# A change to a kernel

A Trainium2 kernel in raw Bass. Each change is traced through the code before it is run; then its result is given, and at the end why.

## The inputs

The reference program's inputs, by name, type and shape:

~~~text
x: float32 [1250, 1024]
src: int32 [20000]
dst: int32 [20000]
L0_gnn_W: float32 [1024, 1024]
L0_gnn_b: float32 [1024]
L0_mix_Wq: float32 [1024, 1024]
L0_mix_bq: float32 [1024]
L0_mix_Wk: float32 [1024, 1024]
L0_mix_bk: float32 [1024]
L0_mix_Wv: float32 [1024, 1024]
L0_mix_bv: float32 [1024]
L0_mix_Wo: float32 [1024, 1024]
L0_mix_bo: float32 [1024]
L0_mix_P: float32 [16, 64, 64]
L0_ffn_Wg: float32 [8, 1024, 128]
L0_ffn_Wu: float32 [8, 1024, 128]
L0_ffn_Wd: float32 [8, 128, 1024]
L0_ffn_Wr: float32 [1024, 8]
L0_ffn_temperature: float32 [1]
~~~

## The kernel

This version passes the check below. Parts that the changes do not touch are left out, as marked.

~~~python
from contextlib import ExitStack
import concourse.bass as bass
import numpy as np
from concourse import mybir
F32 = mybir.dt.float32
F32R = mybir.dt.float32r
F16 = mybir.dt.float16
I32 = mybir.dt.int32
ALU = mybir.AluOpType
ACT = mybir.ActivationFunctionType
AX_X = mybir.AxisListType.X
RMAX = bass.bass_isa.ReduceOp.max
P = 128
N = 1250
D = 1024
NT = (N + P - 1) // P
NP = NT * P
KC = D // P
W = D // 2
BANK = 512
HD = 64
E_EDGES = 20000
NCH = (E_EDGES + 4 * P - 1) // (4 * P) * 4
NEXP = 8
# ... lines 25 to 31 left out
NWIN = NP // WIN
SRCG = NP // 4
# ... lines 34 to 56 left out
    for hf in range(2):
# ... lines 58 to 68 left out
    for hf in range(2):
# ... lines 70 to 76 left out
OXL = OX + 40960
OW0 = OXL + 40960
OW1 = OW0 + 32768
OH = OW1 + 32768
OS = OH + 40960
OC = OS + 21536
# ... lines 83 to 85 left out
def gps_layer(nc, x, src, dst, wk_nat, wq_nat, pbd, bk_col, bq_col, wv_pan, bv, wh_pan, bh, wo_t, bo,
              wgu_pan, wd_pan, wr_t, temp, out):
    ctx = ExitStack()
    with ctx:
        def at(name, shape, dt, off):
            return nc.alloc_sbuf_tensor_at(name, shape, dt, offset=off)
        def sem(name):
            return ctx.enter_context(nc.semaphore(name))
# ... lines 94 to 104 left out
        m_d = dram("m_d", [2, 2, P, KC, W])
        c_d = dram("c_d", [NT, P, NP])
        x1_d = dram("x1_d", [NT, P, D])
        fb_d = dram("fb_d", [1, D])
        wx_d = dram("wx_d", [NEXP, NP])
        (ident, wr, wrs, zlog, wexp, dis, vscale, tmp_t, flag, degi, lnw, stats0, bqf, ones8) = lay_out((
            ("ident", [P, P], F32), ("wr", [P, KC * NEXP], F32), ("wrs", [P, KC, 2 * NEXP], F32R),
            ("zlog", [P, NT * NEXP], F32), ("wexp", [P, NT * NEXP], F32), ("dis", [P, NT], F32),
            ("vscale", [P, NT], F32), ("tmp_t", [P, 2], F32), ("flag", [P, 1], I32), ("degi", [P, 2], F32),
            ("lnw", [P, 2, 20], F32), ("stats0", [P, NT, 12], F32), ("bqf", [P, KC], F32),
# ... lines 115 to 117 left out
        wH = [at(f"w{k}_hi", [P, KC, W], F32R, (OW0, OW1)[k]) for k in range(2)]
        wL = [at(f"w{k}_lo", [P, KC, W], F32R, (OW0, OW1)[k] + 16384) for k in range(2)]
# ... lines 120 to 124 left out
        fbrow = at("fbrow", [1, D], F32, OH + 4 * 2048)
# ... lines 126 to 130 left out
        xb = at("xb", [P, 3, D], F32, OY)
        xn = at("xn", [P, 2, D], F32, OY + 12288)
# ... lines 133 to 150 left out
        woR = [at(f"woR{p}", [P, D], F32, OH + 8192 * p) for p in range(2)]
        woL = [at(f"woL{p}", [P, D], F32R, OH + 8192 * p) for p in range(2)]
        woH = [at(f"woH{p}", [P, D], F32R, OH + 8192 * p + 4096) for p in range(2)]
# ... lines 154 to 157 left out
        bhb = at("bhb", [P, D], F32, OS + 16896)
        htmp = at("htmp", [P, 2, W], F32, OS + 4096)
        qsetH = [at("qs0H", [P, KC, P], F32R, OS + 8192), at("qs1H", [P, KC, P], F32R, OXL + 20480),
                 at("qs2H", [P, KC, P], F32R, OW0 + 20480)]
        qsetL = [at("qs0L", [P, KC, P], F32R, OS + 12288), at("qs1L", [P, KC, P], F32R, OXL + 24576),
                 at("qs2L", [P, KC, P], F32R, OW0 + 24576)]
        xh = at("xh", [P, 3, W], F32, OXL + 28672)
        bob = [at("bob0", [P, W], F32, OXL + 34816), at("bob1", [P, W], F32, OW0 + 28672)]
        coff = [OX + 20480, OX + 30720, OW0, OW0 + 10240]
# ... lines 167 to 172 stand in the diff
        zTs, route_t, route_s, wT = lay_out((
            ("zTs", [2 * NEXP, NP], F32), ("route_t", [P, 9, NT * NEXP], F32), ("route_s", [P, 2, NT], F32),
            ("wT", [NT * NEXP, P], F32)), OW0, OW0 + 10240)
        r_inh, r_dist, r_zone, r_w, r_fb, r_c, r_eq, r_rank, r_mask = (route_t[:, k, :] for k in range(9))
# ... lines 177 to 181 left out
        hT7 = at("hT7", [P, 2, NP], F32R, OS)
        wB = at("wB", [P, 2, 418], F32, OS + 10240)
        sil = at("sil", [P, 2, 418], F32, OS + 10240 + 3360)
        prd = at("prd", [P, 2, 418], F32, OS + 10240 + 6720)
# ... lines 186 to 201 left out
        def bank(b, n=BANK):
            return ps[:, b * BANK:b * BANK + n]
        def job_bank(name):
            return bank(2 + JOB[name] % 3)
        PAIR = ((0, 1), (5, 6), (2, 3), (4, 7))
        D_BANK = (0, 1, 5, 6, 2, 3, 4, 7)
        in_x = [sem(f"in_x{k}") for k in range(3)]
        in_w = [[sem(f"in_w{k}_{piece}") for piece in range(4)] for k in range(2)]
# ... lines 210 to 219 left out
        m_st = [sem(f"m_st{k}") for k in range(2)]
        in_bh = sem("in_bh")
        in_m = [sem(f"in_m{k}") for k in range(2)]
        in_q = [sem(f"in_q{k}") for k in range(2)]
# ... lines 224 to 229 stand in the diff
        in_gu = [[sem(f"in_gu{k}_{g}") for g in range(2)] for k in range(2)]
        in_d = [sem(f"in_d{k}") for k in range(6)]
        in_o = [sem(f"in_o{k}") for k in range(4)]
        o_st = [sem(f"o_st{k}") for k in range(4)]
        ident_ok = sem("ident_ok")
        consts = sem("consts")
        ln_step = sem("ln_step")
# ... lines 237 to 273 left out
        h_lo = sem("h_lo")
# ... lines 275 to 277 left out
        g_done = sem("g_done")
        g_dr = sem("g_dr")
        a_done = sem("a_done")
        a_dr = sem("a_dr")
        x1s = sem("x1s")
# ... lines 283 to 307 left out
        wrs_ok = sem("wrs_ok")
        pads = sem("pads")
        CONSTS = 14 + 5 + len(set(SHARE))
        EDGE_MIN = 5
# ... lines 312 to 319 stand in the diff
                return eq, name[1] + 1
            return ev, JOBS_DVE[name] + 1
        def made(name):
            return mm_done, JOB[name] + 1
# ... lines 324 to 327 left out
        def _(sp):
# ... lines 329 to 338 left out
            def load_panel(k, source):
                for piece in range(4):
                    cols = slice(piece * 2 * W, (piece + 1) * 2 * W)
                    sp.dma_start(wR[k][:].rearrange("q k n -> q (k n)")[:, cols], source[:, cols])\
                        .then_inc(in_w[k][piece], 16)
# ... lines 344 to 352 left out
            sp.dma_start(bvb[:], bv[:, 0:W].to_broadcast([P, W])).then_inc(in_bv, 16)
            sp.dma_start(wr[:], wr_t).then_inc(in_bias, 16)
            sp.dma_start(tmp_t[:, 0:1], temp.to_broadcast([P, 1])).then_inc(in_bias, 16)
# ... lines 356 to 360 left out
            sp.dma_start(kbb[:], fb_d[:, 0:W].to_broadcast([P, W])).then_inc(in_kb, 16)
# ... lines 362 to 368 left out
            sp.dma_start(bvb[:], bv[:, W:D].to_broadcast([P, W])).then_inc(in_bv, 16)
# ... lines 370 to 375 left out
            sp.dma_start(kbb[:], fb_d[:, W:D].to_broadcast([P, W])).then_inc(in_kb, 16)
# ... lines 377 to 396 left out
            def store_m(g, h):
                k = 2 * g + h
                sp.wait_ge(*drained(("m", g, h)))
                sp.dma_start(m_d[h, 0, :, g, :], mH[:, k % 2, :].bitcast(F32)).then_inc(m_st[k % 2], 16)
                sp.dma_start(m_d[h, 1, :, g, :], mL[:, k % 2, :].bitcast(F32)).then_inc(m_st[k % 2], 16)
# ... lines 402 to 411 left out
            sp.dma_start(bhb[:], bh.to_broadcast([P, D])).then_inc(in_bh, 16)
# ... lines 413 to 426 left out
            sp.wait_ge(*made(("q", 23)))
            load_panel(1, wh_pan[1])
            for p in range(2):
# ... lines 430 to 440 stand in the diff
                    sp.wait_ge(g_done, i - 1)
                cols = slice(t * P, (t + 1) * P)
                sp.dma_start(qsetH[k][:].bitcast(F32), qT_d[0, :, :, cols].rearrange("k q n -> q k n"))\
                  .then_inc(in_q[i % 2], 16)
                sp.dma_start(qsetL[k][:].bitcast(F32), qT_d[1, :, :, cols].rearrange("k q n -> q k n"))\
# ... lines 446 to 452 stand in the diff
                t, k = i % NT, i // NT * 2 + i % 2
                if i >= 2:
                    sp.wait_ge(a_done, i - 1)
                sp.dma_start(cR[k][:], c_d[:, :, t * P:(t + 1) * P].rearrange("c q r -> q c r")).then_inc(in_c[i % 2], 16)
            def load_half(t):
                if t >= 3:
                    sp.wait_ge(x1_st[t % 3], 16 * (t // 3))
                    sp.wait_ge(x1s, t - 2)
                sp.dma_start(xh[:, t % 3, :], x[t][:, 0:W]).then_inc(in_xh[t % 3], 16)
# ... lines 462 to 475 stand in the diff
            def load_gu(e):
                p = e % 2
                if e >= 2:
                    sp.wait_ge(up_mm, 3 * (e - 1))
                for g in range(2):
                    source = wgu_pan[e // 4, g].rearrange("q (k n) -> q k n", n=W)[:, :, e % 4 * P:(e % 4 + 1) * P]
# ... lines 482 to 516 stand in the diff
                    sp.wait_ge(prod_step, 2 * (n - 2) + 1)
                first, last = CHUNKS[c]
                sp.dma_start(wB[:, n % 2, 0:last - first], wx_d[e:e + 1, first:last].to_broadcast([P, last - first]))\
                  .then_inc(in_wb[n % 2], 16)
# ... lines 521 to 534 left out
            def load_o(d):
# ... lines 536 to 538 left out
                sp.dma_start(ob[:, d % 4, :], x1_d[t][:, hf * W:(hf + 1) * W]).then_inc(in_o[d % 4], 16)
            load_d0(1)
            for k in range(3):
                sp.wait_ge(x1_st[k], 16 * (8, 6, 6)[k])
            for d in range(4):
                load_o(d)
            for piece in range(4):
                cols = slice(2 * piece, 2 * piece + 2)
                sp.dma_start(d1R[:, cols, :], wd_pan[1].rearrange("q (k n) -> q k n", n=W)[:, cols, :]).then_inc(in_d[2 + piece], 16)
# ... lines 548 to 556 left out
        def _(pool):
            for m in (ident, id16):
                pool.memset(m[:], 0.0).then_inc(ident_ok, 1)
            pool.wait_ge(ident_ok, 2)
            for m in (ident, id16):
# ... lines 562 to 564 left out
            def panel_lo(k, pieces=range(4)):
                for piece in pieces:
                    kcs = slice(2 * piece, 2 * piece + 2)
                    split[0] += 1
                    pool.wait_ge(pan_hi, split[0])
                    pool.tensor_tensor(wL[k][:, kcs, :], wR[k][:, kcs, :], wH[k][:, kcs, :].bitcast(F32),
                                       ALU.subtract).then_inc(pan_lo, 1)
            panel_lo(0)
            for m, value in ((idq, 0.0), (shifted, 0.0), (acc, 0.0), (qmask, 1.0), (key1, -1.0), (key2, -1.0),
                             (cmin, 1000.0), (cmax, -1.0), (kvF0, 0.0), (ones8, 0.0)):
                pool.memset(m[:], value).then_inc(consts, 1)
# ... lines 576 to 585 left out
            pool.tensor_tensor(idq[:], id16[:].unsqueeze(1).to_broadcast([P, 4, P]),
                               qmask[:].unsqueeze(2).to_broadcast([P, 4, P]), ALU.mult).then_inc(consts, 1)
# ... lines 588 to 607 left out
            for w in range(NWIN):
# ... lines 609 to 611 left out
                pool.tensor_tensor(acc[:], acc[:], cw[:, w % 3, :], ALU.add).then_inc(acc_step, 1)
# ... lines 613 to 637 left out
                if 14 <= j < 18:
                    panel_lo(0, (j - 14,))
            panel_lo(1)
            def add_bias(i):
# ... lines 642 to 648 stand in the diff
                    pool.tensor_tensor(xh[:, t % 3, :], xh[:, t % 3, :], bob[0][:], ALU.add).then_inc(x_in, 1)
            def count_low(i):
                k = i // NT * 2 + i % 2
                pool.wait_ge(c_hi, i + 1)
# ... lines 653 to 672 left out
            def down_low(k):
                lo, raw, hi = ((d0L[0], d0R[0], d0H[0]), (d0L[1], d0R[1], d0H[1]), (d1L, d1R, d1H))[k]
                for piece in range((2, 2, 4)[k]):
                    cols = slice(2 * piece, 2 * piece + 2)
                    pool.wait_ge(d_hi, 2 * k + piece + 1)
# ... lines 678 to 696 left out
        def _(act):
            for piece in range(4):
                cols = slice(piece * 2 * W, (piece + 1) * 2 * W)
                act.dma_start(wR[0][:].rearrange("q k n -> q (k n)")[:, cols], wv_pan[0][:, cols]).then_inc(in_w[0][piece], 16)
# ... lines 701 to 705 left out
            def ln1_sqrt(t):
                act.wait_ge(ln_step, LN_STEPS * t + 4)
                act.activation(lnw[:, t % 2, 15:16], lnw[:, t % 2, 14:15], ACT.Sqrt).then_inc(ln_sqrt, 1)
            def ln1_out(t):
                act.wait_ge(ln_step, LN_STEPS * (t + 1))
                if t >= 2:
                    act.wait_ge(t1_done, 2 * (t - 1))
                act.activation(xn[:, t % 2, :], xb[:, t % 3, :], ACT.Identity, scale=lnw[:, t % 2, 18:19],
                               bias=lnw[:, t % 2, 19:20]).then_inc(xn_done, 1)
# ... lines 715 to 718 left out
            def panel_hi(k, piece, use):
                kcs = slice(2 * piece, 2 * piece + 2)
                act.wait_ge(in_w[k][piece], 16 * use)
                act.activation(wH[k][:, kcs, :], wR[k][:, kcs, :], ACT.Copy).then_inc(pan_hi, 1)
            def fold_high(f, kc):
                name = ("fold", f, kc)
                act.wait_ge(*made(name))
                act.activation(wH[(1, 1, 0, 1)[f]][:, kc, :], job_bank(name), ACT.Copy).then_inc(fold_hi, 1)
# ... lines 727 to 733 left out
            for piece in range(1, 4):
                panel_hi(0, piece, 1)
# ... lines 736 to 742 left out
            act.activation(bqf[:], bank(5, KC), ACT.Copy, scale=1.0 / HD ** 0.5).then_inc(bias_ev, 1)
# ... lines 744 to 760 left out
            def features(hf, t):
                act.wait_ge(*drained(("k", hf, t)))
                act.activation(ktmp[:, t % 2, :], ktmp[:, t % 2, :], ACT.Relu, scale=vscale[:, t:t + 1])\
# ... lines 764 to 776 left out
            def q_feature(j):
# ... lines 778 to 784 left out
                act.activation(qF[c][:, 0:n], job_bank(name)[:, 0:n], ACT.Relu, scale=1.0 / HD ** 0.5,
# ... lines 786 to 824 left out
            def h_high(hf, t):
                act.wait_ge(*drained(("h", hf, t)))
                target = hH0[:, t, :] if hf == 0 else xnH[:, 0:4, t * P:(t + 1) * P]
                source = htmp[:, t % 2, :] if hf == 0 else htmp[:, t % 2, :].rearrange("q (k n) -> q k n", k=4)
                act.activation(target, source, ACT.Copy, scale=dis[:, t:t + 1]).then_inc(h_hi, 1)
# ... lines 830 to 842 left out
            def x2_hi(t, h):
                act.wait_ge(t2_done, 2 * t + h + 1)
                target = (x2H0[:, :, t * P:(t + 1) * P], xnH[:, 4:8, t * P:(t + 1) * P])[h]
                act.activation(target, bank(2 + h).rearrange("q (k n) -> q k n", k=4), ACT.Copy).then_inc(x2h, 1)
            def ln2_sqrt(t):
# ... lines 848 to 856 stand in the diff
                for g in range(2):
                    act.wait_ge(in_gu[p][g], 16 * (e // 2 + 1))
                    act.activation(guH[:, p, g], guR[:, p, g], ACT.Copy).then_inc(gu_hi, 1)
            def down_high(k):
                hi, raw = ((d0H[0], d0R[0]), (d0H[1], d0R[1]), (d1H, d1R))[k]
                for piece in range((2, 2, 4)[k]):
                    cols = slice(2 * piece, 2 * piece + 2)
                    act.wait_ge(in_d[2 + piece if k == 2 else k], 16)
                    act.activation(hi[:, cols, :], raw[:, cols, :], ACT.Copy).then_inc(d_hi, 1)
            count_high(0)
            for i in range(2 * NT):
# ... lines 868 to 882 stand in the diff
                act.wait_ge(a_done, 2 * NT)
                act.activation(zTs[:, first * P:last * P], bank((4, 7, 4)[k])[0:2 * NEXP, 0:(last - first) * P],
                               ACT.Copy).then_inc(z_out, 1)
            z_evac(0)
            z_evac(1)
# ... lines 888 to 893 stand in the diff
                act.wait_ge(gate_mm, n + 1)
                if n >= 2:
                    act.wait_ge(prod_step, 2 * (n - 2) + 2)
                act.activation(sil[:, n % 2, 0:cols], bank(PAIR[n % 4][0], cols), ACT.Silu).then_inc(silu_done, 1)
# ... lines 898 to 903 left out
            act.activation(r_inh, r_c, ACT.Exp, scale=-1.0).then_inc(rt_act, 1)
            act.wait_ge(rt, 6)
            act.activation(r_w, r_dist, ACT.Exp, scale=-1.0 / 0.1).then_inc(rt_act, 1)
            act.activation(r_fb, r_dist, ACT.Exp, scale=-1.0 / 0.3).then_inc(rt_act, 1)
# ... lines 908 to 910 left out
            for n in range(24):
# ... lines 912 to 915 left out
                if c == 2 and e + 2 < NEXP:
                    gu_high(e + 2)
# ... lines 918 to 922 left out
        def _(dve):
# ... lines 924 to 928 left out
            def refine(value, y, t, out_y, step, s):
                dve.tensor_tensor(t, y, y, ALU.mult).then_inc(step, 1)
                dve.wait_ge(step, s + 1)
                dve.tensor_tensor(t, t, value, ALU.mult).then_inc(step, 1)
                dve.wait_ge(step, s + 2)
                dve.tensor_scalar(t, t, -0.5, 1.5, ALU.mult, ALU.add).then_inc(step, 1)
# ... lines 935 to 940 stand in the diff
                dve.bn_stats(st[:, 0:6], xt_[:, 0:W]).then_inc(ln_step, 1)
                dve.bn_stats(st[:, 6:12], xt_[:, W:D]).then_inc(ln_step, 1)
                dve.wait_ge(ln_step, s + 2)
                dve.bn_aggr(st[:, 12:14], st[:, 0:12]).then_inc(ln_step, 1)
                dve.wait_ge(ln_step, s + 3)
                dve.tensor_scalar(st[:, 14:15], st[:, 13:14], EPS, None, ALU.add).then_inc(ln_step, 1)
            def ln1_finish(t):
                st, s = lnw[:, t % 2, :], LN_STEPS * t + 4
                dve.wait_ge(ln_sqrt, t + 1)
                if t >= 2:
# ... lines 951 to 957 stand in the diff
                for h in range(2):
                    dve.wait_ge(xh_done, 2 * t + h + 1)
                    cols = (slice(None), slice(4 * h, 4 * h + 4), slice(t * P, (t + 1) * P))
                    dve.tensor_tensor(xnL[cols], bank(h).rearrange("q (k n) -> q k n", k=4),
                                      xnH[cols].bitcast(F32), ALU.subtract).then_inc(xl_done, 1)
            def v_out(hf, t):
# ... lines 964 to 969 left out
                dve.tensor_tensor(vst[:, t, :], job_bank(name), bvb[:], ALU.add).then_inc(ev, 1)
            def k_out(hf, t):
# ... lines 972 to 977 left out
                dve.tensor_tensor(ktmp[:, t % 2, :], job_bank(name), kbb[:], ALU.add).then_inc(ev, 1)
            def fold_low(f, kc):
                name, w = ("fold", f, kc), (1, 1, 0, 1)[f]
                dve.wait_ge(fold_hi, fold_index(f, kc) + 1)
                dve.tensor_tensor(wL[w][:, kc, :], job_bank(name), wH[w][:, kc, :].bitcast(F32), ALU.subtract)\
                   .then_inc(ev, 1)
            def edges_convert():
# ... lines 985 to 988 left out
                edge(dve.tensor_scalar(dmin[:], d5F[:], 0.0, 1000.0, ALU.is_lt, ALU.mult))
                edge(dve.tensor_tensor(dmin[:], dmin[:], d5F[:], ALU.add))
                assert es[0] == EDGE_MIN
            def edges_keys():
# ... lines 993 to 995 left out
                edge(dve.tensor_scalar(vscale[:], rowid[:], float(N), 1.0 / HD ** 0.5, ALU.is_lt, ALU.mult))
                edge(dve.tensor_scalar(srcG[:], srcF[:], float(SRCG), None, ALU.is_ge))
                for g in (2, 3):
                    edge(dve.scalar_tensor_tensor(out=srcG[:], in0=srcF[:], scalar=float(g * SRCG), in1=srcG[:],
                                                  op0=ALU.is_ge, op1=ALU.add))
                edge(dve.scalar_tensor_tensor(out=key2[:, 0:NCH], in0=srcG[:], scalar=-float(SRCG), in1=srcF[:],
                                              op0=ALU.mult, op1=ALU.add))
                edge(dve.scalar_tensor_tensor(out=key1[:, 0:NCH], in0=srcG[:], scalar=float(WIN), in1=d31F[:],
                                              op0=ALU.mult, op1=ALU.add))
                edge(dve.scalar_tensor_tensor(out=key1[:, 0:NCH], in0=d5F[:], scalar=512.0, in1=key1[:, 0:NCH],
                                              op0=ALU.mult, op1=ALU.add))
# ... lines 1007 to 1011 left out
            def edges_inside(a):
                edge(dve.tensor_scalar(cin[:, a, :], iotaW[:], cmin[:, a:a + 1], None, ALU.is_ge))
                edge(dve.scalar_tensor_tensor(out=cin[:, a, :], in0=iotaW[:], scalar=cmax[:, a:a + 1],
                                              in1=cin[:, a, :], op0=ALU.is_le, op1=ALU.mult))
                for j in range(2):
                    edge(dve.tensor_scalar(cx[:, a, j, :], cin[:, a, :], chunk[:, a, j:j + 1], None, ALU.mult))
# ... lines 1018 to 1022 left out
            def edges_row():
                dve.wait_ge(range_mm, 3)
                edge(dve.tensor_scalar(row4[:, 0, :], bank(5)[0:1, 0:NWIN], 1000.0, float(NCH - 1), ALU.add, ALU.min))
                edge(dve.tensor_tensor(row4[:, 2, :], row4[:, 0, :], share[:], ALU.add))
                edge(dve.scalar_tensor_tensor(out=row4[:, 1, :], in0=row4[:, 2, :], scalar=1.0,
                                              in1=bank(5)[0:1, NWIN:2 * NWIN], op0=ALU.add, op1=ALU.max))
# ... lines 1029 to 1071 left out
            def kv_out(hf):
                target = (kvF0, kvF1)[hf]
# ... lines 1074 to 1076 left out
                for k in range(2):
                    own = slice(k * HD, (k + 1) * HD)
                    dve.tensor_copy(target[own, :, own], bank(5).rearrange("q (g m) -> q g m", g=4)[own, :, own])\
# ... lines 1080 to 1103 left out
            for j in range(24):
# ... lines 1105 to 1108 left out
                if j == 0:
                    for hf in range(2):
                        own = slice(4 * hf, 4 * hf + 4)
# ... lines 1112 to 1118 left out
                if j == 4:
# ... lines 1120 to 1122 left out
                    refine(dtmp[:, 0, :], dtmp[:, 2, :], dtmp[:, 3, :], dis[:], dg, 2)
                    dve.wait_ge(dg_max, 2)
                    dve.tensor_scalar(flag[:], degi[:, 1:2], float(EXACT_COUNT), None, ALU.is_gt).then_inc(dg_max, 1)
            def h_out(hf, t):
# ... lines 1127 to 1130 left out
                dve.tensor_tensor(htmp[:, t % 2, :], job_bank(name), bhb[:, hf * W:(hf + 1) * W], ALU.add)\
                   .then_inc(ev, 1)
            def h_low(hf, t):
# ... lines 1134 to 1136 left out
                else:
                    cols = slice(t * P, (t + 1) * P)
                    low, high = xnL[:, 0:4, cols], xnH[:, 0:4, cols]
                    source = htmp[:, t % 2, :].rearrange("q (k n) -> q k n", k=4)
                dve.scalar_tensor_tensor(out=low, in0=source, scalar=dis[:, t:t + 1], in1=high.bitcast(F32),
                                         op0=ALU.mult, op1=ALU.subtract).then_inc(h_lo, 1)
            dve.wait_ge(in_bh, 16)
            for c in range(3):
                dve.wait_ge(q_st[c], 32 * KC)
            for hf in range(2):
# ... lines 1147 to 1164 stand in the diff
                dve.bn_aggr(st[:, 12:14], stats0[:, t, :]).then_inc(x1s, 1)
                dve.wait_ge(x1s, s + 2)
                dve.tensor_scalar(st[:, 14:15], st[:, 13:14], EPS, None, ALU.add).then_inc(x1s, 1)
                dve.wait_ge(x1_sqrt, t + 1)
                if t >= 2:
# ... lines 1170 to 1176 stand in the diff
                    dve.wait_ge(x2h, 2 * t + h + 1)
                    cols = slice(t * P, (t + 1) * P)
                    low = (x2L0[:, :, cols], xnL[:, 4:8, cols])[h]
# ... lines 1180 to 1192 stand in the diff
                rs[0] += 1
                dve.wait_ge(rt, rs[0])
            def by_tile(m):
                return m.rearrange("q (t e) -> q t e", e=NEXP)
            def spread(m):
                return m.unsqueeze(2).to_broadcast([P, NT, NEXP])
# ... lines 1199 to 1202 left out
            dve.tensor_scalar(zlog[:], bank(7, NT * NEXP), tmp_t[:, 1:2], None, ALU.mult).then_inc(z_step, 1)
# ... lines 1204 to 1206 left out
            route(dve.tensor_scalar(r_inh, r_inh, 1.0, None, ALU.add))
            route(dve.reciprocal(r_inh, r_inh))
            route(dve.tensor_scalar(r_dist, r_inh, CENTER, None, ALU.subtract))
            route(dve.tensor_scalar(r_c, r_inh, -1.0, CENTER, ALU.mult, ALU.add))
            route(dve.tensor_tensor(r_dist, r_dist, r_c, ALU.max))
            route(dve.tensor_scalar(r_zone, zlog[:], ZONE_HIGH, None, ALU.is_le))
            route(dve.scalar_tensor_tensor(out=r_zone, in0=zlog[:], scalar=ZONE_LOW, in1=r_zone, op0=ALU.is_ge,
                                           op1=ALU.mult))
            dve.wait_ge(rt_act, 2)
            route(dve.tensor_tensor(r_w, r_w, r_zone, ALU.mult))
            route(dve.tensor_reduce(r_s, by_tile(r_w), AX_X, ALU.add))
# ... lines 1218 to 1222 left out
            for k in range(2):
                route(dve.tensor_reduce(r_s, by_tile(r_c), AX_X, ALU.max))
                route(dve.tensor_tensor(by_tile(r_eq), by_tile(r_c), spread(r_s), ALU.is_equal))
                route(dve.tensor_tensor(r_eq, r_eq, r_rank, ALU.mult))
                route(dve.tensor_reduce(r_s, by_tile(r_eq), AX_X, ALU.max))
                route(dve.tensor_tensor(by_tile(r_eq), by_tile(r_eq), spread(r_s), ALU.is_equal))
                if k == 0:
                    route(dve.tensor_copy(r_mask, r_eq))
                    route(dve.scalar_tensor_tensor(out=r_c, in0=r_eq, scalar=-2.0, in1=r_c, op0=ALU.mult,
                                                   op1=ALU.add))
            route(dve.tensor_tensor(r_mask, r_mask, r_eq, ALU.add))
            route(dve.tensor_tensor(r_fb, r_fb, r_mask, ALU.mult))
            def normalise(m):
                route(dve.tensor_reduce(r_s, by_tile(m), AX_X, ALU.add))
                route(dve.tensor_scalar(r_s, r_s, 1e-8, None, ALU.max))
                route(dve.reciprocal(r_s, r_s))
                route(dve.tensor_tensor(by_tile(m), by_tile(m), spread(r_s), ALU.mult))
            normalise(r_fb)
            route(dve.tensor_tensor(by_tile(r_fb), by_tile(r_fb), spread(r_none), ALU.mult))
            route(dve.tensor_scalar(r_none, r_none, -1.0, 1.0, ALU.mult, ALU.add))
            route(dve.tensor_tensor(by_tile(r_w), by_tile(r_w), spread(r_none), ALU.mult))
            route(dve.tensor_tensor(r_w, r_w, r_fb, ALU.add))
# ... lines 1245 to 1247 left out
            def product(n):
# ... lines 1249 to 1254 left out
                dve.tensor_tensor(prd[:, n % 2, 0:cols], bank(PAIR[n % 4][1], cols), wB[:, n % 2, 0:cols], ALU.mult)\
# ... lines 1256 to 1258 left out
                dve.tensor_tensor(prd[:, n % 2, 0:cols], prd[:, n % 2, 0:cols], sil[:, n % 2, 0:cols], ALU.mult)\
# ... lines 1260 to 1262 left out
            for d in range(2 * NT):
                dve.wait_ge(in_o[d % 4], 16 * (d // 4 + 1))
                dve.wait_ge(d_mm, d + 1)
                dve.tensor_tensor(ob[:, d % 4, :], bank(D_BANK[d % 8]), ob[:, d % 4, :], ALU.add).then_inc(d_dr, 1)
        @block.tensor
        def _(pe):
# ... lines 1269 to 1271 left out
            def transposes(t):
                pe.wait_ge(xn_done, t + 1)
                for h in range(2):
                    if t:
                        pe.wait_ge(xl_done, 2 * (t - 1) + h + 1)
                    for k in range(4):
                        kc = 4 * h + k
                        mm = pe.transpose(bank(h)[:, k * P:(k + 1) * P], xn[:, t % 2, kc * P:(kc + 1) * P], ident[:])
                    mm.then_inc(t1_done, 1)
# ... lines 1281 to 1283 left out
            def rows(name, t, w, ready=None):
                free_bank(name)
                target, cols = job_bank(name), slice(t * P, (t + 1) * P)
                for kc in range(KC):
                    if ready is not None and kc % 2 == 0:
                        pe.wait_ge(pan_lo, ready + kc // 2 + 1)
                    pe.matmul(target, xnH[:, kc, cols], wH[w][:, kc, :], start=(kc == 0), stop=False)
                    pe.matmul(target, xnH[:, kc, cols], wL[w][:, kc, :], start=False, stop=False)
                    mm = pe.matmul(target, xnL[:, kc, cols], wH[w][:, kc, :], start=False, stop=(kc == KC - 1))
                mm.then_inc(mm_done, 1)
            def fold(f, kc):
# ... lines 1295 to 1297 left out
                for g in range(4):
                    mm = pe.matmul(job_bank(name)[:, g * P:(g + 1) * P], foldin[:, n % 2, g, :],
                                   pbd_s[:, f % 2 * 4 + g, :], start=True, stop=True)
                mm.then_inc(mm_done, 1)
            def folded_biases():
# ... lines 1303 to 1306 left out
                for c in range(KC):
                    mm = pe.matmul(bank(5)[:, c:c + 1], pbd_s[:, c, :], bqc[:, c:c + 1], start=True, stop=True)
                mm.then_inc(bias_mm, 1)
            def chunk_windows():
                pe.wait_ge(edge_step, EDGE_MIN)
                pe.wait_ge(bias_ev, 1)
                for a, m in enumerate((d5F, dmin)):
                    pe.transpose(bank(6)[:, 2 * a * P:2 * a * P + P], m[:, 0:P], ident[:])
                    mm = pe.transpose(bank(6)[0:NCH - P, 2 * a * P + P:2 * a * P + 2 * P], m[:, P:NCH], ident[:])
                mm.then_inc(range_mm, 1)
            def window_chunks():
                pe.wait_ge(edge_step, EDGE_IN)
                for j in range(2):
                    for a in range(2):
                        col = (2 * j + a) * P
                        mm = pe.transpose(bank(7)[0:NWIN, col:col + P], cx[:, a, j, :], ident[:])
                mm.then_inc(range_mm, 1)
            def range_row():
                pe.wait_ge(edge_step, EDGE_PAIR)
                for j in range(2):
                    mm = pe.matmul(bank(5)[0:1, j * NWIN:(j + 1) * NWIN], first2[:, j:j + 1], ident[0:NWIN, 0:NWIN],
                                   start=True, stop=True)
                mm.then_inc(range_mm, 1)
# ... lines 1330 to 1344 left out
            def window(w):
                p, target = w % 2, bank(6 + w % 2, SRCG)
# ... lines 1347 to 1351 left out
                for n in range(SEEN[w], SEEN[w + 1]):
                    pe.wait_ge(hot_ready, n + 1)
                    pe.matmul(target, hot1[:, n % RING, :], hot2[:, n % RING, :], start=(n == SEEN[w]), stop=False)\
# ... lines 1355 to 1357 left out
                with pe.Fori(first + SHARE[w], stop):
                    n = pe.snap(rests[p])
                    pe.wait_ge(rest_ready[p], n + 1)
                    pe.matmul(target, rest1[:, p, :], rest2[:, p, :], start=False, stop=False)\
# ... lines 1362 to 1364 left out
                pe.matmul(target, idq[:, g, :], shifted[:, col:col + SRCG], start=False, stop=True)\
                  .then_inc(win_mm, 1)
            def kv(hf, t):
# ... lines 1368 to 1370 left out
                for g in range(4):
                    mm = pe.matmul(bank(5)[:, g * P:(g + 1) * P], vst[:, t, g * P:(g + 1) * P],
                                   ktmp[:, t % 2, g * P:(g + 1) * P], start=(t == 0 and g == 0),
                                   stop=(t == NT - 1 and g == 3))
                mm.then_inc(kv_done, 1)
# ... lines 1376 to 1392 left out
            def columns(name, m, c, w):
                free_bank(name)
                first, last = CHUNKS[c]
                target, block_cols = job_bank(name)[:, 0:last - first], slice(m % 4 * P, (m % 4 + 1) * P)
                for kc in range(KC):
                    pe.matmul(target, wH[w][:, kc, block_cols], xnH[:, kc, first:last], start=(kc == 0), stop=False)
                    pe.matmul(target, wH[w][:, kc, block_cols], xnL[:, kc, first:last], start=False, stop=False)
                    mm = pe.matmul(target, wL[w][:, kc, block_cols], xnH[:, kc, first:last], start=False,
                                   stop=(kc == KC - 1))
                mm.then_inc(mm_done, 1)
            def mixed(g, h):
                name, cols = ("m", g, h), slice(h * W, (h + 1) * W)
# ... lines 1405 to 1412 left out
            def degrees():
                pe.wait_ge(acc_step, NWIN)
                for c in range(NT):
                    g, col = c * P // SRCG, c * P % SRCG
                    if col + P <= SRCG:
                        mm = pe.matmul(bank(6)[:, c:c + 1], acc[:, col:col + P], qmask[:, g:g + 1], start=True, stop=True)
                    else:
                        for r, cols, q in ((0, slice(col, SRCG), g), (HD, slice(0, HD), g + 1)):
                            mm = pe.matmul(bank(6)[r:r + HD, c:c + 1], acc[:, cols], qmask[:, q:q + 1], start=True,
                                           stop=True)
                mm.then_inc(deg_mm, 1)
# ... lines 1424 to 1436 left out
            for hf in range(2):
                for t in range(NT):
                    rows(("h", hf, t), t, hf, ready=8 + 4 * hf if t == 0 else None)
            def mixture(i):
# ... lines 1441 to 1447 stand in the diff
                    pe.matmul(bank(i % 2), qsetH[k][:, kc, :], wH[hf][:, kc, :], start=(kc == 0), stop=False)
                    pe.matmul(bank(i % 2), qsetH[k][:, kc, :], wL[hf][:, kc, :], start=False, stop=False)
                    mm = pe.matmul(bank(i % 2), qsetL[k][:, kc, :], wH[hf][:, kc, :], start=False, stop=(kc == KC - 1))
                mm.then_inc(g_done, 1)
            def aggregate(i):
# ... lines 1453 to 1457 left out
                target = bank(5 + i % 2) if hf == 0 else bank(5 + i % 2).rearrange("q (k n) -> q k n", k=4)
                pe.wait_ge(c_hi, i + 1)
                pe.wait_ge(c_lo, i + 1)
                if i % NT == 0:
                    pe.wait_ge(h_lo, NT * (hf + 1))
                if i >= 2:
                    pe.wait_ge(a_dr, i - 1)
                for c in range(NT):
                    pe.matmul(target, cH[k][:, c, :], h_rows(True, c), start=(c == 0), stop=False)
                with pe.If(big != 0):
                    for c in range(NT):
                        pe.matmul(target, cL[k][:, c, :], h_rows(True, c), start=False, stop=False)
                for c in range(NT):
                    mm = pe.matmul(target, cH[k][:, c, :], h_rows(False, c), start=False, stop=(c == NT - 1))
                mm.then_inc(a_done, 1)
            def x2_transposes(t):
                pe.wait_ge(x2n, t + 1)
                for h in range(2):
                    if t:
# ... lines 1477 to 1483 stand in the diff
                cols, n = slice(first * P, last * P), (last - first) * P
                target = bank((4, 7, 4)[k])
                pe.wait_ge(x2l, 2 * last)
# ... lines 1487 to 1490 left out
                for kc in range(KC):
                    pe.matmul(target[0:2 * NEXP, 0:n], wrs[:, kc, :], x2H(kc)[:, cols], start=(kc == 0), stop=False)
                    mm = pe.matmul(target[0:NEXP, 0:n], wrs[:, kc, 0:NEXP], x2L(kc)[:, cols], start=False,
                                   stop=(kc == KC - 1))
                mm.then_inc(z_mm, 1)
            def logits():
                pe.wait_ge(z_out, 3)
                for t in range(NT):
                    mm = pe.matmul(bank(7)[:, t * NEXP:(t + 1) * NEXP], zTs[:, t * P:(t + 1) * P], ones8[:], start=True,
                                   stop=True)
                mm.then_inc(zs_mm, 1)
# ... lines 1502 to 1511 left out
            def expert(n, g):
                e, c = n // 3, n % 3
                p, (first, last) = e % 2, CHUNKS[c]
                target = bank(PAIR[n % 4][g], last - first)
# ... lines 1516 to 1520 left out
                for kc in range(KC):
                    high, low = guH[:, p, g, kc, :], guL[:, p, g, kc, :]
                    pe.matmul(target, high, x2H(kc)[:, first:last], start=(kc == 0), stop=False)
                    pe.matmul(target, high, x2L(kc)[:, first:last], start=False, stop=False)
                    mm = pe.matmul(target, low, x2H(kc)[:, first:last], start=False, stop=(kc == KC - 1))
# ... lines 1526 to 1533 stand in the diff
            logits()
            for n in range(1, 3):
                for g in range(2):
                    expert(n, g)
            pe.wait_ge(rt, ROUTE_STEPS)
            pe.transpose(bank(4)[0:NT * NEXP, 0:P], wexp[:], ident[:]).then_inc(wT_mm, 1)
# ... lines 1540 to 1543 left out
            def down(d, first, last):
                hf, t = d // NT, d % NT
                target, cols = bank(D_BANK[d % 8]), slice(t * P, (t + 1) * P)
# ... lines 1547 to 1552 left out
                for e in range(first, last):
# ... lines 1554 to 1565 left out
                    pe.matmul(target, hi[:, cols], high, start=(e == 0), stop=False)
                    pe.matmul(target, hi[:, cols], low, start=False, stop=False)
                    mm = pe.matmul(target, lo[:, cols], high, start=False, stop=(e == KC - 1))
                if last == KC:
                    mm.then_inc(d_mm, 1)
# ... lines 1571 to 1579 left out
def _layouts(np, x, src, dst, L0_gnn_W, L0_gnn_b, L0_mix_Wq, L0_mix_bq, L0_mix_Wk, L0_mix_bk, L0_mix_Wv, L0_mix_bv,
# ... lines 1581 to 1587 left out
    xp = np.zeros((NP, D), dtype=x.dtype)
# ... lines 1589 to 1593 left out
    gate_up = np.stack([_panels(w.transpose(1, 0, 2).reshape(D, D), np) for w in (L0_ffn_Wg, L0_ffn_Wu)], axis=1)
    return [xp.reshape(NT, P, D), edges(src), edges(dst), rows(L0_mix_Wk), rows(L0_mix_Wq), pbd,
            L0_mix_bk.reshape(KC, P).T, L0_mix_bq.reshape(KC, P).T, _panels(L0_mix_Wv.T, np),
            L0_mix_bv.reshape(1, D), _panels(L0_gnn_W.T, np), L0_gnn_b.reshape(1, D),
            L0_mix_Wo.T.reshape(KC, P, D), L0_mix_bo.reshape(1, D), gate_up,
            _panels(L0_ffn_Wd.reshape(D, D), np), rows(L0_ffn_Wr).reshape(P, KC * NEXP),
            L0_ffn_temperature.reshape(1, 1)]
def kernel(**inputs):
# ... lines 1602 to 1610 left out
    args.append(nc.dram_tensor("out", (NT, P, D), F32, kind="ExternalOutput").ap())
    gps_layer(nc, *args)
    r = run_bass_kernel_spmd(nc, [arrays], core_ids=[0])
    return r.results[0]["out"].reshape(NP, D)[:N]
~~~

## The check

Each version is built for the chip and then run in the instruction-level simulator with its race detector on. The run must end, and the outputs must be finite and agree with the reference within bounds. A version can fail by a data race, a semaphore race, a deadlock, NaN or inf, wrong values, a read of memory that it has not written, or a refusal by the build. The simulator fills memory that was never written with NaN and refuses most reads of bytes that still belong to an earlier tile. The race detector takes semaphore waits and drains, with what follows from them, as order. Queue order serves between TensorE's matmuls and transposes, except in the row-tile case below; on another engine it does not order a compute instruction's write after an earlier compute instruction's read, whatever the distance. It also counts as data races, when nothing orders them, two engines on one PSUM bank and 32-partition quadrant, reads included; two matmuls from different row tiles of one tiling mode into one bank and quadrant; and two Pool instructions in which different Q7 cores both read or both write the same 16 partitions, the cores being counted from each operand's start partition. A wait on an engine's compute instruction covers its earlier compute instructions. Most reads of SBUF or PSUM bytes last written under another tensor's name are refused, padding included.

## Change 1, to the kernel above

~~~diff
--- before.py
+++ after.py
@@ -167,6 +167,7 @@
         cR = [at(f"cR{k}", [P, NT, P], F32, coff[k]) for k in range(4)]
         cL = [at(f"cL{k}", [P, NT, P], F32R, coff[k]) for k in range(4)]
         cH = [at(f"cH{k}", [P, NT, P], F32R, coff[k] + 5120) for k in range(4)]
+        xz = at("xz", [P, D], F32, OS + 8192)
         xt = [at(f"xt{k}", [P, D], F32, OS + (0, 4096, 16384)[k]) for k in range(3)]
         x2H0 = at("x2H0", [P, 4, NP], F32R, OH)
         x2L0 = at("x2L0", [P, 4, NP], F32R, OH + 20480)
@@ -224,6 +225,8 @@
         in_c = [sem(f"in_c{k}") for k in range(2)]
         in_bo = sem("in_bo")
         in_xh = [sem(f"in_xh{k}") for k in range(3)]
+        in_rest = [sem(f"in_rest{k}") for k in range(3)]
+        in_sum = [sem(f"in_sum{k}") for k in range(3)]
         x1_st = [sem(f"x1_st{k}") for k in range(3)]
         wx_st = sem("wx_st")
         in_wb = [sem(f"in_wb{k}") for k in range(2)]
@@ -312,8 +315,8 @@
         EDGE_IN = 14 + 4 + 8
         EDGE_PAIR = EDGE_IN + 2
         EDGE_STEPS = EDGE_PAIR + 4
-        LN_STEPS = 10
-        X2_STEPS = 9
+        LN_STEPS = 9
+        X2_STEPS = 8
         ROUTE_STEPS = 47
         def drained(name):
             if name[0] == "q":
@@ -430,11 +433,10 @@
                 sp.wait_ge(m_st[p], 32 * KC)
             for c in range(3):
                 sp.wait_ge(q_st[c], 32 * KC)
-            def load_m(h):
-                for half in range(2):
-                    cols = slice(4 * half, 4 * half + 4)
-                    sp.dma_start(wH[h][:, cols, :].bitcast(F32), m_d[h, 0, :, cols, :]).then_inc(in_m[h], 16)
-                    sp.dma_start(wL[h][:, cols, :].bitcast(F32), m_d[h, 1, :, cols, :]).then_inc(in_m[h], 16)
+            def load_m(h, piece):
+                cols = slice(2 * piece, 2 * piece + 2)
+                sp.dma_start(wH[h][:, cols, :].bitcast(F32), m_d[h, 0, :, cols, :]).then_inc(in_m[h], 16)
+                sp.dma_start(wL[h][:, cols, :].bitcast(F32), m_d[h, 1, :, cols, :]).then_inc(in_m[h], 16)
             def load_q(i):
                 t, k = i % NT, (0, 1, 0, 2)[i // NT * 2 + i % 2]
                 if i >= 2:
@@ -446,7 +448,8 @@
                   .then_inc(in_q[i % 2], 16)
             load_q(0)
             sp.wait_ge(*made(("h", 0, NT - 1)))
-            load_m(0)
+            for piece in range(4):
+                load_m(0, piece)
             for w in range(NWIN - 3, NWIN):
                 sp.wait_ge(c_st[w % 3], 16 * (w // 3 + 1))
             def load_c(i):
@@ -462,14 +465,14 @@
             def store_half(t):
                 sp.wait_ge(a_dr, t + 1)
                 sp.dma_start(x1_d[t][:, 0:W], xh[:, t % 3, :]).then_inc(x1_st[t % 3], 16)
-            def load_full(t):
+            def load_rest(t):
                 if t >= 3:
                     sp.wait_ge(t2_done, 2 * (t - 2))
-                else:
-                    for k in range(3):
-                        sp.wait_ge(x1_st[k], 16 * (4, 3, 3)[k])
-                sp.dma_start(xt[t % 3][:, 0:W], x1_d[t][:, 0:W]).then_inc(in_xh[t % 3], 16)
-                sp.dma_start(xt[t % 3][:, W:D], x[t][:, W:D]).then_inc(in_xh[t % 3], 16)
+                sp.dma_start(xt[t % 3][:, W:D], x[t][:, W:D]).then_inc(in_rest[t % 3], 16)
+            def load_sum(t):
+                if t < 3:
+                    sp.wait_ge(x1_st[t], 16 * (4, 3, 3)[t])
+                sp.dma_start(xt[t % 3][:, 0:W], x1_d[t][:, 0:W]).then_inc(in_sum[t % 3], 16)
             def store_full(t):
                 sp.wait_ge(a_dr, NT + t + 1)
                 sp.dma_start(x1_d[t][:, W:D], xt[t % 3][:, W:D]).then_inc(x1_st[t % 3], 16)
@@ -482,35 +485,44 @@
                     sp.dma_start(guR[:, p, g], source).then_inc(in_gu[p][g], 16)
             sp.wait_ge(*made(("h", 1, NT - 1)))
             load_c(0)
+            load_q(1)
             load_half(0)
             sp.dma_start(bob[0][:], bo[:, 0:W].to_broadcast([P, W])).then_inc(in_bo, 16)
-            load_q(1)
+            load_c(1)
             load_half(1)
             load_half(2)
-            load_c(1)
-            load_m(1)
             for i in range(2 * NT):
-                t = i % NT
-                if i == NT - 2:
-                    sp.wait_ge(g_done, NT)
-                    sp.dma_start(bob[1][:], bo[:, W:D].to_broadcast([P, W])).then_inc(in_bo, 16)
+                t = i - NT
                 if i + 2 < 2 * NT:
                     load_q(i + 2)
-                    load_c(i + 2)
-                else:
+                if i == NT - 1:
+                    sp.dma_start(bob[1][:], bo[:, W:D].to_broadcast([P, W])).then_inc(in_bo, 16)
+                if 1 <= i <= NT:
+                    store_half(i - 1)
+                elif i > NT:
+                    store_full(t - 1)
+                if 1 <= i and i + 1 < 2 * NT:
+                    load_c(i + 1)
+                if 2 <= i < NT - 1:
+                    load_half(i + 1)
+                if 1 <= i <= 4:
+                    load_m(1, i - 1)
+                if i == 5:
+                    sp.wait_ge(h_lo, 2 * NT)
+                if 5 <= i < 8:
+                    load_rest(i - 5)
+                if i == NT:
+                    load_sum(1)
+                    load_sum(2)
+                if i == NT + 1:
+                    load_sum(0)
+                if t >= 2 and t + 1 < NT:
+                    load_rest(t + 1)
+                    load_sum(t + 1)
+                if i + 2 >= 2 * NT:
                     sp.wait_ge(g_done, 2 * NT)
                     load_gu(i + 2 - 2 * NT)
-                if i < NT:
-                    store_half(t)
-                    if t >= 1 and t + 2 < NT:
-                        load_half(t + 2)
-                else:
-                    store_full(t)
-                if i == NT - 1:
-                    for k in range(3):
-                        load_full(k)
-                if i > NT and t + 2 < NT:
-                    load_full(t + 2)
+            store_full(NT - 1)
             def load_wb(n):
                 e, c = n // 3, n % 3
                 if n >= 2:
@@ -642,7 +654,7 @@
                 hf, t = i // NT, i % NT
                 pool.wait_ge(in_bo, 16 * (hf + 1))
                 if hf:
-                    pool.wait_ge(in_xh[t % 3], 16 * (4, 3, 3)[t % 3] + 32 * (t // 3 + 1))
+                    pool.wait_ge(in_rest[t % 3], 16 * (t // 3 + 1))
                     pool.tensor_tensor(xt[t % 3][:, W:D], xt[t % 3][:, W:D], bob[1][:], ALU.add).then_inc(x_in, 1)
                 else:
                     pool.wait_ge(in_xh[t % 3], 16 * (t // 3 + 1))
@@ -848,9 +860,12 @@
                 act.wait_ge(x1s, NT + X2_STEPS * t + 3)
                 act.activation(lnw[:, t % 2, 15:16], lnw[:, t % 2, 14:15], ACT.Sqrt).then_inc(x1_sqrt, 1)
             def ln2_out(t):
-                act.wait_ge(x1s, NT + X2_STEPS * t + 9)
-                act.wait_ge(x1_st[t % 3], 16 * ((4, 3, 3)[t % 3] + t // 3 + 1))
-                act.activation(xt[t % 3][:], xt[t % 3][:], ACT.Identity, scale=lnw[:, t % 2, 18:19],
+                target = xz if t == NT - 1 else xt[t % 3]
+                act.wait_ge(x1s, NT + X2_STEPS * (t + 1))
+                act.wait_ge(in_sum[t % 3], 16 * (t // 3 + 1))
+                if t < NT - 1:
+                    act.wait_ge(x1_st[t % 3], 16 * ((4, 3, 3)[t % 3] + t // 3 + 1))
+                act.activation(target[:], xt[t % 3][:], ACT.Identity, scale=lnw[:, t % 2, 18:19],
                                bias=lnw[:, t % 2, 19:20]).then_inc(x2n, 1)
             def gu_high(e):
                 p = e % 2
@@ -868,15 +883,17 @@
                 t = i - NT
                 if i + 1 < 2 * NT:
                     count_high(i + 1)
+                if t == NT - 1:
+                    ln2_sqrt(t)
                 if t >= 1:
                     for h in range(2):
                         x2_hi(t - 1, h)
-                if i == 2 * NT - 1:
-                    for e in range(2):
-                        gu_high(e)
+                if 0 <= t < NT - 1:
+                    ln2_sqrt(t)
                 if t >= 0:
-                    ln2_sqrt(t)
                     ln2_out(t)
+                if t == NT - 2:
+                    gu_high(0)
             def z_evac(k):
                 first, last = ((0, 4), (4, 7), (7, 10))[k]
                 act.wait_ge(z_mm, k + 1)
@@ -888,6 +905,7 @@
             for h in range(2):
                 x2_hi(NT - 1, h)
             z_evac(2)
+            gu_high(1)
             def gate(n):
                 c = n % 3
                 cols = CHUNKS[c][1] - CHUNKS[c][0]
@@ -935,6 +953,13 @@
                 dve.wait_ge(step, s + 3)
                 dve.tensor_tensor(out_y, y, t, ALU.mult).then_inc(step, 1)
                 dve.wait_ge(step, s + 4)
+            def refine_row(value, y, t, out_y, step, s):
+                dve.tensor_scalar(t, y, y, value, ALU.mult, ALU.mult).then_inc(step, 1)
+                dve.wait_ge(step, s + 1)
+                dve.tensor_scalar(t, t, -0.5, 1.5, ALU.mult, ALU.add).then_inc(step, 1)
+                dve.wait_ge(step, s + 2)
+                dve.tensor_scalar(out_y, y, t, None, ALU.mult).then_inc(step, 1)
+                dve.wait_ge(step, s + 3)
             def ln1_stats(t):
                 xt_, st, s = xb[:, t % 3, :], lnw[:, t % 2, :], LN_STEPS * t
                 dve.wait_ge(in_x[t % 3], 16 * (t // 3 + 1))
@@ -951,7 +976,7 @@
                     dve.wait_ge(xn_done, t - 1)
                 dve.reciprocal(st[:, 16:17], st[:, 15:16]).then_inc(ln_step, 1)
                 dve.wait_ge(ln_step, s + 1)
-                refine(st[:, 14:15], st[:, 16:17], st[:, 17:18], st[:, 18:19], ln_step, s + 1)
+                refine_row(st[:, 14:15], st[:, 16:17], st[:, 17:18], st[:, 18:19], ln_step, s + 1)
                 dve.tensor_scalar(st[:, 19:20], st[:, 12:13], st[:, 18:19], -1.0, ALU.mult, ALU.mult)\
                    .then_inc(ln_step, 1)
             def x_low(t):
@@ -1147,18 +1172,21 @@
                 for t in range(NT):
                     h_out(hf, t)
                     h_low(hf, t)
-            def mix(i):
-                hf, t = i // NT, i % NT
-                target = xt[t % 3][:, W:D] if hf else xh[:, t % 3, :]
+            def mix_target(i):
+                return xt[i % NT % 3][:, W:D] if i >= NT else xh[:, i % NT % 3, :]
+            def add_mixture(i):
                 dve.wait_ge(x_in, i + 1)
                 dve.wait_ge(g_done, i + 1)
-                dve.tensor_tensor(target, bank(i % 2), target, ALU.add).then_inc(g_dr, 1)
+                dve.tensor_tensor(mix_target(i), bank(i % 2), mix_target(i), ALU.add).then_inc(g_dr, 1)
+            def add_sums(i):
                 dve.wait_ge(g_dr, i + 1)
                 dve.wait_ge(a_done, i + 1)
-                dve.scalar_tensor_tensor(out=target, in0=bank(5 + i % 2), scalar=dis[:, t:t + 1], in1=target,
-                                         op0=ALU.mult, op1=ALU.add).then_inc(a_dr, 1)
+                dve.scalar_tensor_tensor(out=mix_target(i), in0=bank(5 + i % 2), scalar=dis[:, i % NT:i % NT + 1],
+                                         in1=mix_target(i), op0=ALU.mult, op1=ALU.add).then_inc(a_dr, 1)
+            def sum_stats(i):
+                hf, t = i // NT, i % NT
                 dve.wait_ge(a_dr, i + 1)
-                dve.bn_stats(stats0[:, t, 6 * hf:6 * hf + 6], target).then_inc(x1s, 1)
+                dve.bn_stats(stats0[:, t, 6 * hf:6 * hf + 6], mix_target(i)).then_inc(x1s, 1)
             def ln2(t):
                 st, s = lnw[:, t % 2, :], NT + X2_STEPS * t
                 dve.wait_ge(x1s, s + 1)
@@ -1170,7 +1198,7 @@
                     dve.wait_ge(x2n, t - 1)
                 dve.reciprocal(st[:, 16:17], st[:, 15:16]).then_inc(x1s, 1)
                 dve.wait_ge(x1s, s + 4)
-                refine(st[:, 14:15], st[:, 16:17], st[:, 17:18], st[:, 18:19], x1s, s + 4)
+                refine_row(st[:, 14:15], st[:, 16:17], st[:, 17:18], st[:, 18:19], x1s, s + 4)
                 dve.tensor_scalar(st[:, 19:20], st[:, 12:13], st[:, 18:19], -1.0, ALU.mult, ALU.mult).then_inc(x1s, 1)
             def x2_low(t):
                 for h in range(2):
@@ -1180,13 +1208,19 @@
                     high = (x2H0[:, :, cols], xnH[:, 4:8, cols])[h]
                     dve.tensor_tensor(low, bank(2 + h).rearrange("q (k n) -> q k n", k=4), high.bitcast(F32),
                                       ALU.subtract).then_inc(x2l, 1)
+            add_mixture(0)
             for i in range(2 * NT):
                 t = i - NT
-                if t >= 1:
+                if i + 1 < 2 * NT:
+                    add_mixture(i + 1)
+                add_sums(i)
+                if 1 <= t < NT - 1:
                     x2_low(t - 1)
-                mix(i)
+                sum_stats(i)
                 if t >= 0:
                     ln2(t)
+                if t == NT - 1:
+                    x2_low(t - 1)
             x2_low(NT - 1)
             def route(ins):
                 ins.then_inc(rt, 1)
@@ -1441,7 +1475,7 @@
                 hf, k = i // NT, (0, 1, 0, 2)[i // NT * 2 + i % 2]
                 pe.wait_ge(in_q[i % 2], 32 * (i // 2 + 1))
                 if i % NT == 0:
-                    pe.wait_ge(in_m[hf], 64)
+                    pe.wait_ge(in_m[hf], 128)
                 if i >= 2:
                     pe.wait_ge(g_dr, i - 1)
                 for kc in range(KC):
@@ -1477,7 +1511,7 @@
                         pe.wait_ge(x2l, 2 * (t - 1) + h + 1)
                     for k in range(4):
                         kc = 4 * h + k
-                        mm = pe.transpose(bank(2 + h)[:, k * P:(k + 1) * P], xt[t % 3][:, kc * P:(kc + 1) * P], ident[:])
+                        mm = pe.transpose(bank(2 + h)[:, k * P:(k + 1) * P], (xz if t == NT - 1 else xt[t % 3])[:, kc * P:(kc + 1) * P], ident[:])
                     mm.then_inc(t2_done, 1)
             def router(k):
                 first, last = ((0, 4), (4, 7), (7, 10))[k]
@@ -1526,8 +1560,8 @@
                 mm.then_inc((gate_mm, up_mm)[g], 1)
             router(0)
             router(1)
+            pe.wait_ge(a_dr, 2 * NT)
             x2_transposes(NT - 1)
-            pe.wait_ge(a_dr, 2 * NT)
             expert(0, 0)
             router(2)
             expert(0, 1)
~~~

### Trace

1. Hunks in order.
 - `xz` is a new [P, D] F32 at OS+8192..12288. New semaphores `in_rest`, `in_sum`, three each.
 - `LN_STEPS` goes 10 to 9, `X2_STEPS` 9 to 8.
 - `load_m(h, piece)` sends pairs of kc, `in_m` total 128. `load_full` splits into `load_rest` (xt upper half) and `load_sum` (xt lower half from `x1_d`).
 - The SP loop is reordered: c, q, half, m, rest, sum, gu and the stores move.
 - Pool `add_bias` waits on `in_rest`.
 - ACT: `ln2_out` writes `xz` for t=9; `ln2_sqrt`, `x2_hi` and `gu_high` are reordered.
 - DVE: `refine_row` is added; `mix` is split into `add_mixture`, `add_sums`, `sum_stats`; `x2_low` moves.
 - PE: `in_m` wait 128, transposes read `xz` for t=9, the `a_dr` wait moves before the last transposes.

2. Step counts. ln1 has bn_stats twice, bn_aggr and add (4), reciprocal (5), `refine_row` (8), bias (9), which equals `LN_STEPS`. ln2(t) starts at s = 10+8t: `sum_stats` s+1, aggr s+2, add s+3, reciprocal s+4, `refine_row` s+7, bias s+8. `ln2_out` waits 10+8(t+1), and `ln2_sqrt` waits s+3. For t=0: 18 and 13; for t=9: 90 and 85. Consistent. In `refine_row` both scalars are fp32 [P,1] operands, legal by the Trainium skill's VectorE page, and each dependent step has a wait. Closed.

3. `xz` bytes. They equal qs0H (OS+8192..12288), last read by mixture(18). `ln2_out(9)` needs x1s 90, which follows `add_mixture(19)` and its g_done 20. ACT writes `xz` under that name before PE reads it after x2n 10. wB (from OS+10240) is loaded after routing, which follows those transposes. Closed. `xt[0]` is no longer overwritten at t=9, so ACT drops its x1_st 128 wait. hT7 (OS..OS+10240) is written later, and the SP lines that place `load_wb` against the x1_st 128 wait are left out, so nothing is concluded there.

4. Does DVE deadlock through the early `add_mixture(i+1)`? Example i=2: `add_mixture(3)` needs load_half(3). SP at i=2 first passes store_half(1) (a_dr 2, from add_sums(1) in DVE trip 1), load_c(3) (a_done 2), then x1_st[0]>=16 and x1s>=1. All come from earlier work. For i=8, load_half(9) needs x1_st[0]>=48 and x1s>=7, also earlier. For i=9, `add_mixture(10)` needs load_rest(0), issued at SP i=5 after h_lo 20. No cycle here. The main PE loop is left out. On the tail, ACT issues ln2_sqrt(9) before x2_hi(8), while DVE issues ln2(9) before x2_low(8), so they agree.

5. Loads of m, q and c. `load_m(1, 0..3)` gives 4*32 = 128, and so does `load_m(0, ...)`. load_q(11) waits g_done 10 before qs2, bob[1] and coff[2] overlay w0, and load_c(10) is issued after it at i=9. load_c runs 2..19 over the loop, with 0 and 1 before it. load_rest(0..2) overwrites htmp and bhb bytes only after h_lo 20. Closed.

6. xh against x2_low. x2_low(0) writes xnL[:,4:8], including bytes in xh[1] (OXL+30720..31232). ln2_out(0) needs in_sum[0] 16; before issuing that load SP has waited on x1_st[1], x1_st[2] and x1_st[0]. That closes slot 1 on full counts. Slot 0's count is examined next.

7. x1_st counts, by slot. `store_half(t)` and `store_full(t)` both increment x1_st[t%3]. Slot 0 gets halves 0,3,6,9 (64), then fulls 0,3,6,9. `load_sum` waits `16 * (4, 3, 3)[t]`.
 - SP i=10: `elif i > NT` is false and `1 <= i <= NT` holds, so store_half(9) is issued (x1_st[0] toward 64). Then load_sum(1) waits x1_st[1]>=48 and load_sum(2) waits x1_st[2]>=48. Slots 1 and 2 have had only halves 1,4,7 and 2,5,8, so those waits are exact.
 - SP i=11, t=1: load_q(13), then `store_full(t - 1)` = store_full(0), which waits a_dr 11 and issues a DMA with `then_inc(x1_st[0], 16)`. Then load_c(12). Only then, under `if i == NT + 1`, `load_sum(0)` does `sp.wait_ge(x1_st[0], 64)`.
 
 By that point 80 increments have been issued: 48 covered by load_half(9)'s wait, 16 from store_half(9), 16 from store_full(0).

8. Does anything order store_half(9) complete before store_full(0) is issued? The waits on x1_st[0] before that are load_half(3), (6), (9), which need 16, 32, 48. load_q(13) waits g_done 12 and load_c(12) waits a_done 11; neither involves the store. ACT's `ln2_out(0)` does wait x1_st[0]>=80, but it first waits in_sum[0], so it comes after. No wait on x1_st[0] orders them.

9. Consequence. If both stores were in flight, the value 64 could be reached by a mixture of the two stores' increments. The Trainium skill's DMA page says a DMA's +1 increments come from up to 16 independent engines, and that when two DMAs in flight share a semaphore a threshold can pass before the earlier one has landed. SP issue order alone does not help, since completion is not FIFO per issuing engine. In the old code `load_full` waited 64 at i=9, after store_half(9) and before any store_full, so the count was exact. The new position is after store_full(0).

10. Does a data access suffer first? load_sum(0) itself reads `x1_d[0]`, stored by store_half(0), already covered by the 16 wait. Row 9 is read by load_sum(9) much later, and ln2_out(0)'s wait for 80 requires both stores. The immediate suspect is therefore the wait itself.

11. Forecast: steps, overlays, counts and the visible DVE/ACT order close. The remaining suspected fault is structural: `load_sum(0)` waits for 64 on x1_st[0] after store_half(9) and store_full(0) have both been issued on it. The order of issue is fixed in the SP program, so a detector would meet it on every schedule. A semaphore race is expected.

Verdict before the run: it fails with a semaphore race (chance of passing: 7 in 100).

### Result

The version passed the check. It also gave the right result on a Trainium2 chip.

## Why change 1 passed

A near version deadlocked:

~~~text
DeadlockException: Deadlock detected!
simulate(): machine quiescent with 40 timeline(s) still parked — deadlock:
  core 0 I-1233: parked on SemWait { wait: SyncWait { sync_type: semaphore, id: 136, ant_name: Some("in_bo"), wait_mode: sem_ge_imm, wait_value: Some(32), wait_reg: None }, receive_overhead_ns: 8 }
  core 0 I-12393: parked on SemWait { wait: SyncWait { sync_type: semaphore, id: 217, ant_name: Some("g_dr"), wait_mode: sem_ge_imm, wait_value: Some(11), wait_reg: None }, receive_overhead_ns: 29 }
~~~

From that version to this one:

~~~diff
--- before.py
+++ after.py
@@ -496,4 +496,6 @@
                 if i + 2 < 2 * NT:
                     load_q(i + 2)
+                if i == NT - 1:
+                    sp.dma_start(bob[1][:], bo[:, W:D].to_broadcast([P, W])).then_inc(in_bo, 16)
                 if 1 <= i <= NT:
                     store_half(i - 1)
@@ -511,5 +513,4 @@
                     load_rest(i - 5)
                 if i == NT:
-                    sp.dma_start(bob[1][:], bo[:, W:D].to_broadcast([P, W])).then_inc(in_bo, 16)
                     load_sum(1)
                     load_sum(2)
~~~

The riskiest place is the start of the second half. DVE now runs `add_mixture(i + 1)` before `add_sums(i)`, so `add_mixture(10)` precedes `add_sums(9)`. It needs x_in 11, and Pool reaches that only after `pool.wait_ge(in_bo, 16 * (hf + 1))`, which is 32.

At `if i == NT - 1`, SP issues the bob[1] load before store_half(8), and therefore before store_half(9), which waits a_dr 10.

The near version issued it at `i == NT`, after store_half(9). SP then needed add_sums(9), which stood behind add_mixture(10), Pool and that load. The in_bo 32 wait in the message is that cycle. The g_dr 11 wait is likely mixture(12) on PE. The deciding rule, in-order issue plus these waits, comes from the code.

The early load is safe for its bytes. bob[1] lies at OW0+28672, inside wL[0], and the old explicit g_done wait is gone. load_q(11), just before it, waits g_done 10, so mixtures 0 to 9 have finished.

The trace in hindsight. Step 11 and the verdict failed. Of steps 8 and 9 this holds: `load_sum(0)` waits 64 after store_half(9) and store_full(0) have both been issued, and the passing version has this. Step 11 assumed without support that a detector would report it; the run reported nothing, and why is not pinned down. Were the DMA page's mixed-increment hazard to arise, the printed code would make it harmless here: x1_d[0]'s lower half was covered by load_half(3)'s wait for 16, as step 10 noted, and ln2_out(0) waits for the full 80. xh slot 0 (OXL+28672..30720) meets xnL only in tiles 6 to 9 of kc 5, written after that wait.

Step 4 examined i=9 but named only load_rest(0) as add_mixture(10)'s need. It omitted in_bo 32, the dependence that decides the near version. Step 5 named bob[1] only for its overlay.

To carry over. When a consumer is moved one trip ahead of the step that frees its producer's queue, list every load that the first trip of the next phase needs, one-off loads such as a bias included, and check that each is issued before the queue waits on the delayed step. Where a semaphore wait looks ambiguous, also trace what the later DMA's own waits depend on before ranking it as the failure.
